# A change to a kernel

A Trainium2 kernel in raw Bass. Each change is traced through the code before it is run; then its result is given, and at the end why.

## The inputs

From the reference program:

~~~python
kernel_name = 'mk_adaln_d1_jaxref_r2_58bae6'
_drawn_inputs = setup_inputs
def setup_inputs(seed: int=0):
    np.random.seed(seed)
    _w = jnp.asarray
    def _L0_attn_setup():
        import jax, jax.numpy as jnp
        import numpy as np
        B, T, D, H = (4, 512, 512, 16)
        key = jax.random.key(seed)
        ks = jax.random.split(key, 7)
        x = jax.random.normal(ks[0], (B, T, D), dtype=jnp.float32)
        scale = 0.02
        Wq = jax.random.normal(ks[1], (D, D), dtype=jnp.float32) * scale
        Wk = jax.random.normal(ks[2], (D, D), dtype=jnp.float32) * scale
        Wv = jax.random.normal(ks[3], (D, D), dtype=jnp.float32) * scale
        bq = jax.random.normal(ks[4], (D,), dtype=jnp.float32) * scale
        bk = jax.random.normal(ks[5], (D,), dtype=jnp.float32) * scale
        bv = jax.random.normal(ks[6], (D,), dtype=jnp.float32) * scale
        temperature = jnp.ones((H, 1, 1), dtype=jnp.float32)
        return {'x': x, 'Wq': Wq, 'bq': bq, 'Wk': Wk, 'bk': bk, 'Wv': Wv, 'bv': bv, 'temperature': temperature}
    _L0_attn_in = _L0_attn_setup()
    def _L0_ffn_setup():
        import jax, jax.numpy as jnp
        import numpy as np
        CAPACITY_FACTOR = 0.5
        key = jax.random.key(seed)
        ks = jax.random.split(key, 5)
        B, S, D, F = (4, 2048, 512, 2048)
        scale_in = 1.0 / np.sqrt(D)
        scale_ff = 1.0 / np.sqrt(F)
        return {'hidden_states': jax.random.normal(ks[0], (B, S, D), dtype=jnp.float32), 'w_router': jax.random.normal(ks[1], (D,), dtype=jnp.float32) * scale_in, 'W1': jax.random.normal(ks[2], (D, F), dtype=jnp.float32) * scale_in, 'b1': jnp.zeros((F,), dtype=jnp.float32), 'W2': jax.random.normal(ks[3], (F, D), dtype=jnp.float32) * scale_ff, 'b2': jnp.zeros((D,), dtype=jnp.float32)}
    _L0_ffn_in = _L0_ffn_setup()
    _L0_c = _w((lambda *s: np.random.randn(*s).astype(np.float32) * 0.05)(8, 512))
    _L0_wmod = _w((lambda *s: np.random.randn(*s).astype(np.float32) * 0.05)(512, 6 * 512) * 512 ** (-0.5))
    _d = {'L0_attn_x': _L0_attn_in['x'], 'L0_attn_Wq': _L0_attn_in['Wq'], 'L0_attn_bq': _L0_attn_in['bq'], 'L0_attn_Wk': _L0_attn_in['Wk'], 'L0_attn_bk': _L0_attn_in['bk'], 'L0_attn_Wv': _L0_attn_in['Wv'], 'L0_attn_bv': _L0_attn_in['bv'], 'L0_attn_temperature': _L0_attn_in['temperature'], 'L0_ffn_w_router': _L0_ffn_in['w_router'], 'L0_ffn_W1': _L0_ffn_in['W1'], 'L0_ffn_b1': _L0_ffn_in['b1'], 'L0_ffn_W2': _L0_ffn_in['W2'], 'L0_ffn_b2': _L0_ffn_in['b2'], 'L0_c': _L0_c, 'L0_wmod': _L0_wmod}
    _x0 = _d['L0_attn_x']
    _d['L0_attn_x'] = jax.random.normal(jax.random.fold_in(jax.random.key(seed), 1), (8, 1024, 512), dtype=_x0.dtype)
    del _x0
    return _d
def setup_inputs(seed=0):
    import zlib
    import numpy as np
    out = dict(_drawn_inputs(seed))
    spreads = {'L0_attn_temperature': (1.0, 0.6), 'L0_ffn_b1': (0.0, 0.8), 'L0_ffn_b2': (0.0, 0.711)}
    factors = {'L0_attn_Wq': 6.634,
     'L0_attn_bq': 8.0,
     'L0_attn_Wk': 7.442,
     'L0_attn_bk': 8.0,
     'L0_attn_Wv': 7.631,
     'L0_attn_bv': 8.0}
    for name, (base, spread) in spreads.items():
        noise = np.random.default_rng([zlib.crc32(name.encode()), seed]).standard_normal(out[name].shape)
        drawn = base * np.exp(spread * noise) if base else spread * noise
        out[name] = jnp.asarray(drawn.astype(out[name].dtype))
    for name, factor in factors.items():
        out[name] = (out[name] * factor).astype(out[name].dtype)
    return out
~~~

## The kernel

This version passes the check below. Parts that the changes do not touch are left out, as marked.

~~~python
from contextlib import ExitStack
import concourse.bass as bass
from concourse import mybir
P = 128
B, T, D = 8, 1024, 512
H = 16
DH = D // H
F = 2048
KEEP = T // 2
CC = D // P
FC = F // P
HG = P // DH
TG = HG * DH * 2
SUBS = 2
PAIRS = SUBS * (T // P)
GB = T // TG
NG = B * GB
NQ = T // P
WS = 64.0
EPS = 1e-5
SLOTS = 3
PROBS = 8
BIG = 1.0e6
GATE_MIN = 0.25
# ... lines 25 to 33 left out
AHEAD = 2 * SUBS
class Ranks:
    def __init__(self, nc, ctx):
# ... lines 37 to 43 left out
        self.earlier = sb("earlier", [P, P], BF16)
        self.tok_i = sb("tok_i", [P, B * TB], I32)
        self.e_neg = sb("e_neg", [P, B * TB])
        self.tokens = sb("tokens", [P, B * TB, 2])
# ... lines 48 to 50 left out
        self.before = sb("before", [P, TB])
# ... lines 52 to 57 left out
        self.s_const = sem("s_numbers")
# ... lines 59 to 65 left out
def count_before(nc, dve, r, t, count):
    own = t * P
    if t >= 1:
        dve.wait_ge(r.s_cmp, count(COUNTS, 3 * t - 2))
        nc.vector.tensor_scalar(r.cmp_out[:, 0:own], r.srow[:, 0:own], r.s8[:, t:t + 1], 0.0, ALU.is_ge, ALU.add,
                                accum_out=r.before[:, t:t + 1]).then_inc(r.s_cmp, 1)
def count_above(nc, dve, r, t, count):
    own = t * P
    nc.vector.tensor_scalar(r.cmp_out[:, own:T], r.srow[:, own:T], r.s8[:, t:t + 1], 0.0, ALU.is_gt, ALU.add,
# ... lines 75 to 77 left out
    nc.vector.scalar_tensor_tensor(out=r.tie_out[:], in0=r.srow[:, own:own + P], scalar=r.s8[:, t:t + 1],
                                   in1=r.earlier[:], op0=ALU.is_equal, op1=ALU.mult,
                                   accum_out=r.ties[:, t:t + 1]).then_inc(r.s_cmp, 1)
def find_slots(nc, dve, r, tokens_b, count):
    dve.wait_ge(r.s_cmp, count(COUNTS, COUNTS))
    nc.vector.tensor_tensor(r.rank[:], r.above[:], r.ties[:], ALU.add).then_inc(r.s_rank, 1)
    dve.wait_ge(r.s_rank, count(RANK_STEPS, 1))
    nc.vector.tensor_tensor(r.rank[:], r.rank[:], r.before[:], ALU.add).then_inc(r.s_rank, 1)
    dve.wait_ge(r.s_rank, count(RANK_STEPS, 2))
    nc.vector.tensor_scalar(r.drop[:], r.rank[:], float(KEEP), BIG, ALU.is_ge, ALU.mult).then_inc(r.s_rank, 1)
    dve.wait_ge(r.s_rank, count(RANK_STEPS, 3))
    nc.vector.tensor_copy(r.tok8[:], tokens_b)
    nc.vector.scalar_tensor_tensor(out=r.slot[:], in0=r.rank[:], scalar=r.first[:, 0:1], in1=r.drop[:],
                                   op0=ALU.add, op1=ALU.add).then_inc(r.s_slot, 1)
    nc.vector.tensor_scalar(r.first[:], r.first[:], float(KEEP), None, ALU.add).then_inc(r.s_rank, 1)
# ... lines 93 to 97 left out
def block_phases(nc, x, w_qkv, b_qkv, temperature, w_router, w_ffn, c, w_mod, out, h_rows, mod_rows, sel_rows, score_rows, r):
# ... lines 99 to 101 left out
    W1, b1, W2, b2 = w_ffn
    out_rows = out.rearrange("b t d -> (b t) d")
    sel_b = sel_rows.rearrange("(b k s) w -> b s k w", b=B, s=P)
    x_g = x.rearrange("b (g s h d t) c -> (b g) h t d s c", g=GB, s=SUBS, h=2, t=2)
    out_g = out.rearrange("b (g s h d t) c -> (b g) h t d s c", g=GB, s=SUBS, h=2, t=2)
    h_g = h_rows.rearrange("(n s h d t) c -> n h t d s c", n=NG, s=SUBS, h=2, t=2)
    with ExitStack() as ctx:
# ... lines 109 to 114 left out
        W_LEN, H_LEN, S_LEN, KV_LEN = 2 * CC * D, 2 * CC * 2 * P, 2 * HG * 2 * D, 4 * D
# ... lines 116 to 125 left out
        temp_all = sb("temp_all", [P, H], F32)
        temp_col = sb("temp_col", [P, GB], F32)
# ... lines 128 to 133 left out
        xt = [room3[:, (i + 1) // 2, 2 * ((i + 1) % 2):2 * ((i + 1) % 2) + 2, :] for i in range(3)] + [sb("xt3", [P, SUBS, D], F32)]
        xhat = room3[:, 0, 0:2, :]
        stats1 = sb("stats1", [P, SUBS, 6], F32)
        mv1 = sb("mv1", [P, SUBS, 2], F32)
        var1 = sb("var1", [P, SUBS], F32)
        nmean1 = sb("nmean1", [P, SUBS], F32)
        rstd1 = sb("rstd1", [P, SUBS], F32)
# ... lines 141 to 144 left out
        stacks = [room2[:, 0:S_LEN].rearrange("p (k h n) -> p k h n", k=2, h=HG), sb("stacks1", [P, 2, HG, 2 * D], F16)]
        qT = [sb(f"qT{i}", [P, CC, 2 * P], F32) for i in range(2)]
        qn = sb("qn", [P, 2, 2, 2, DH], F32)
# ... lines 148 to 151 left out
        x2 = [sb(f"x2_{i}", [P, SUBS, D], F32) for i in range(2)]
        stats2 = sb("stats2", [P, SUBS, 6], F32)
        mv2 = sb("mv2", [P, SUBS, 2], F32)
        var2 = sb("var2", [P, SUBS], F32)
        nmean2 = sb("nmean2", [P, SUBS], F32)
        rstd2 = sb("rstd2", [P, SUBS], F32)
        hbuf = sb("hbuf", [P, 2, SUBS, D], F32)
        base = sb("base", [P, 2, SUBS, D], F32)
# ... lines 160 to 162 left out
        cT = sb("cT", [P, CC, DH], F32)
        first_sb = sb("first_sb", [P, D // 2], F32)
        one_row = sb("one_row", [P, 1], F32)
        mod_b = base[:, 0, 0]
        sign, size = hbuf[0:2 * DH, 0, 0], hbuf[0:2 * DH, 0, 1]
        acc = pb("acc", [P, D])
        sc = pb("sc", [P, SLOTS, 2 * D])
# ... lines 170 to 173 left out
        b1_col = sb("b1_col", [P, FC], F32)
# ... lines 175 to 191 left out
        ff2 = [sc[:, 1 + k // 2, (k % 2) * D:(k % 2 + 1) * D] for k in range(KT)]
        ff = [sc[:, 0, k * D:(k + 1) * D] for k in range(2)]
        aux = [pj[:], acc[:]]
        s_stage = [sem(f"s_stage{i}") for i in range(8)]
        s_b = sem("s_b")
# ... lines 197 to 220 left out
        s_bk = sem("s_bk")
        s_rt = sem("s_rt")
# ... lines 223 to 232 left out
        s_modst = sem("s_modst")
        s_stk = [[[sem(f"s_stk{k}{i}{s}") for s in range(SUBS)] for i in range(2)] for k in range(2)]
# ... lines 235 to 237 left out
        s_const = sem("s_const")
        s_v = sem("s_v")
        s_wsplit = sem("s_wsplit")
# ... lines 241 to 243 left out
        s_mod = sem("s_mod")
        s_modc = sem("s_modc")
        s_modv = sem("s_modv")
# ... lines 247 to 250 left out
        s_tok = sem("s_tok")
        s_temp = sem("s_temp")
        s_bias = sem("s_bias")
        v_hi = sem("v_hi")
        s_one = sem("s_one")
# ... lines 256 to 267 left out
        kv_evac = sem("kv_evac")
# ... lines 269 to 277 left out
        qn_done = sem("qn_done")
        pv_done = sem("pv_done")
        acc_free = sem("acc_free")
# ... lines 281 to 295 left out
        LATE_MODS = ((2, 0), (5, 3), (4, 1), (3, 2))
        UNITS = 2 * PAIRS
        RING = UNITS + 1
        T_AT = 20
        LAG = 4
# ... lines 301 to 307 left out
        def pair_no(b, g, p):
            return b * (GB * PAIRS) + (g * PAIRS + p + 1)
        def slot(g, v):
            return sc[:, (g * RING + v) % SLOTS, :]
        assert GB * RING % SLOTS == 0 and GB * UNITS % PROBS == 0
        ALL_PAIRS = NG * PAIRS + LAG
# ... lines 314 to 317 left out
        KEPT_FROM = (FC - CC, FC - CC - 1)
        def nth(n, per, off):
            return n * per + off
        def only(per, off):
# ... lines 322 to 328 stand in the diff
        def _(sp):
            for i in range(2):
                sp.sem_inc(s_st[i], 16)
            def load_x(i, n):
                for h2 in range(2):
                    for t in range(2):
                        at = DH * (2 * h2 + t)
                        sp.dma_start(xt[i][at:at + DH], x_g[n, h2, t]).then_inc(s_x[i], 16)
# ... lines 337 to 342 left out
            sp.dma_start(bk_stage, bk.partition_broadcast(P)).then_inc(s_bk, 16)
            sp.dma_start(temp_all[:], temperature.rearrange("h a b -> (h a b)").partition_broadcast(P)).then_inc(s_bk, 16)
# ... lines 345 to 348 left out
            with nc.allow_non_contiguous_dma(reason="512 biases, once"):
# ... lines 350 to 353 left out
            sp.dma_start(router_row[:], w_router.partition_broadcast(P)).then_inc(s_rt, 16)
            def replicate(m_par, k, split_count, heads=range(HG)):
                src, parts = ((k16, (0, 0, 1, 1)), (v16, (0, 1, 0, 1)))[k]
                sp.wait_ge(kv_split, split_count)
                for hq in heads:
                    for blk in range(P // DH):
                        sp.dma_start(stacks[m_par][DH * blk:DH * (blk + 1), k, hq, :],
                                     src[DH * hq:DH * (hq + 1), parts[blk], :]).then_inc(s_stk[k][m_par][hq // 2], 16)
            def store_rows(n, par):
                for h2 in range(2):
                    for t in range(2):
                        at = DH * (2 * h2 + t)
                        sp.dma_start(h_g[n, h2, t], hbuf[at:at + DH, par]).then_inc(s_st[par], 16)
                        sp.dma_start(out_g[n, h2, t], base[at:at + DH, par]).then_inc(s_st[par], 16)
            sp.wait_ge(s_wsplit, 4)
            replicate(0, 0, 2, range(HG // 2))
# ... lines 370 to 381 stand in the diff
                with nc.allow_non_contiguous_dma(reason="4 byte scores, a few thousand in all"):
                    sp.dma_start(score_rows[k].rearrange("(t p) -> p t", p=P), scores[:, bass.ds(k * TB + AHEAD, TB)]).then_inc(s_sc, 16)
            def load_scores(bat):
                sp.dma_start(r.srow[:], score_rows[bat].partition_broadcast(P)).then_inc(r.s_srow, 16)
            def load_kept(n):
                with nc.allow_non_contiguous_dma(reason="number and weight of 512 tokens"):
# ... lines 388 to 397 left out
                sp.dma_start(stage[:, j % 2], src).then_inc(s_stage[j], 16)
            def body(b, last):
                ahead = [number(b * GB + g + 3 if g + 3 < GB else ((b + 1) % B) * GB + (g + 3) % GB) for g in range(GB)]
                before = [number(b * GB + g - 1 if g >= 1 else ((b + B - 1) % B) * GB + GB - 1) for g in range(GB)]
# ... lines 402 to 407 stand in the diff
                        sp.wait_ge(s_sc, 16 * (B - 1))
                        load_scores(0)
                    if last and g == GB - 1:
                        load_kept(0)
# ... lines 412 to 427 left out
                    if g == 0:
                        for j in range(1, 4):
                            sp.dma_start(rows[:, j, :], mod_rows[b, j].partition_broadcast(P)).then_inc(s_rows, 16)
# ... lines 431 to 436 left out
            sp.wait_ge(pv_done, ALL_PAIRS)
            sp.dma_start(b2_row, b2.partition_broadcast(P)).then_inc(s_b, 16)
            sp.dma_start(gb_row[:, 0], mod_rows[0, 3].partition_broadcast(P)).then_inc(s_gb[0], 16)
            for j in range(4, 7):
                load_weights(j)
            for n in ORDER:
# ... lines 443 to 453 left out
                if n + 1 < B:
                    if n >= 1:
                        sp.wait_ge(s_gbb2, n)
                    sp.dma_start(gb_row[:, (n + 1) % 2], mod_rows[n + 1, 3].partition_broadcast(P)).then_inc(s_gb[(n + 1) % 2], 16)
# ... lines 458 to 463 left out
        def _(pe):
            def scores_of(b, g, p, h2):
                v = ring_at(p, h2)
                hq, i = 2 * (p // NQ) + h2, p % NQ
                pe.wait_ge(slot_free, freed(b, g, v))
                for half in range(2):
                    mm = nc.tensor.matmul(slot(g, v)[:, half * D:(half + 1) * D],
                                          stacks[g % 2][:, 0, hq, i * P:(i + 1) * P],
                                          stacks[g % 2][:, 1, hq, half * D:(half + 1) * D], start=True, stop=True)
                mm.then_inc(score_pe, 1)
            def kv_slice(par, kk, dst=pj[:], parts=False):
                w, p = (wk16, wv16)[kk // 2], kk % 2
                terms = [(cc, a, z) for cc in range(CC) for a, z in ((0, 0), (1, 0), (0, 1))]
                for t, (cc, a, z) in enumerate(terms):
                    if parts and t % 3 == 0:
                        pe.wait_ge(h_part, cc + 1)
                    mm = nc.tensor.matmul(dst, hT16[par][:, a, cc, p * P:(p + 1) * P], w[:, z, cc, :],
# ... lines 481 to 483 left out
                mm.then_inc(kv_pe, 1)
            def q_slice(par, s, dst=pj[:]):
                for ci in range(2):
                    co = 2 * s + ci
                    terms = [(cc, a, z) for cc in range(CC) for a, z in ((0, 0), (1, 0), (0, 1))]
                    for t, (cc, a, z) in enumerate(terms):
                        mm = nc.tensor.matmul(dst[:, ci * 2 * P:(ci + 1) * 2 * P],
# ... lines 491 to 494 left out
                mm.then_inc(q_pe, 1)
            def transposes(dst):
                for cc in range(CC):
                    for s in range(SUBS):
                        mm = nc.tensor.transpose(dst[:, (cc * SUBS + s) * P:(cc * SUBS + s + 1) * P],
                                                 xhat[:, s, cc * P:(cc + 1) * P], ident[:])
                mm.then_inc(t_pe, 1)
            def whole(piece):
                for _ in piece:
                    pass
            def products(p):
                i = p % NQ
                for h2 in range(2):
                    for half in range(2):
                        at = DH * (2 * h2 + half)
                        mm = nc.tensor.matmul(acc[at:at + DH, :], qn[:, (p // 2) % 2, p % 2, h2, :],
                                              probs[:, (2 * p + h2) % PROBS, half * D:(half + 1) * D],
                                              start=(i == 0), stop=(i == NQ - 1))
                return mm
            pe.wait_ge(s_id, 2)
            pe.wait_ge(s_c, 16)
            for cc in range(CC):
                mm = nc.tensor.transpose(pj[:, cc * B:(cc + 1) * B], c_sb[:, cc * P:(cc + 1) * P], ident[0:B, 0:B])
            mm.then_inc(s_ct, 1)
            def first_modulation(cc):
                pe.wait_ge(s_wa[cc], 16)
                for i in range(4):
                    mm = nc.tensor.matmul(first_ps[DH * i:DH * (i + 1), :], cT[:, cc, :], wa_stage[:, cc, i * (D // 2):(i + 1) * (D // 2)],
                                          start=(cc == 0), stop=(cc == CC - 1))
                mm.then_inc(s_mod, 1)
            def late_modulation(cc):
                pe.wait_ge(s_wb[cc], 16)
# ... lines 527 to 533 stand in the diff
                whole(kv_slice(0, kk, kv_first[kk], kk == 0))
            pe.wait_ge(s_ctc, 1)
            for cc in range(CC):
                first_modulation(cc)
            pe.wait_ge(s_first, 1)
            for k in range(2):
                mm = nc.tensor.transpose(first_t[:, k * P:(k + 1) * P], first_sb[:, k * P:(k + 1) * P], ident[:])
            mm.then_inc(s_ct, 1)
            pe.wait_ge(s_xhat, 1)
            transposes(sc[:, 2, :])
            pe.wait_ge(acc_free, 1)
            for s in range(SUBS):
                nc.tensor.matmul(acc[:], ident[:], xhat[:, s, :], start=True, stop=True)
            for kk in range(4):
                keys_or_values(kk)
            pe.wait_ge(kv_evac, 2)
            pe.wait_ge(s_wsplit, 6)
            whole(q_slice(0, 0, q_first[0]))
            whole(q_slice(0, 1, q_first[1]))
# ... lines 553 to 564 stand in the diff
                for kt in range(KT):
                    mm = nc.tensor.transpose(dst[:, kt * P:(kt + 1) * P], hs[n % 2][:, kt, cc * P:(cc + 1) * P], ident[:])
                mm.then_inc(ft_pe, 1)
            def body(b, last):
                for g in range(GB):
                    n4 = b * (GB * 4) + 4 * (g + 1)
                    n2 = b * (GB * 2) + 2 * (g + 1)
                    nxt = (g + 1) % 2
                    end = last and g == GB - 1
                    for p in range(PAIRS):
                        if p % NQ == 0:
# ... lines 576 to 585 stand in the diff
                                cc = KEPT_AT.index(p)
                                if cc == 0:
                                    pe.wait_ge(q_evac, 2 * NG)
                                else:
                                    pe.wait_ge(ft_lo, cc)
                                transpose_kept(0, cc, aux[0])
                        elif p < 12:
                            if p % 3 == 0:
# ... lines 594 to 596 left out
                                else:
                                    pe.wait_ge(kv_evac, n4 + p // 3)
# ... lines 599 to 604 left out
                        elif p % 2 == 0:
                            if p == 12:
                                pe.wait_ge(kv_evac, n4 + 4)
# ... lines 608 to 620 left out
            for p in range(PAIRS, PAIRS + LAG):
                pe.wait_ge(qn_done, B * (GB * PAIRS // 2) + (p - PAIRS) // 2 + 1)
                products(p - LAG).then_inc(pv_done, 1)
            def ff1(n, f):
# ... lines 625 to 631 left out
                for t, (cc, a, z) in enumerate(terms):
                    if f == 0 and t % 3 == 0:
                        pe.wait_ge(ft_lo, nth(n, CC, cc + 1))
                    mm = nc.tensor.matmul(ff[f % 2], w1_16[:, z, cc, f * P:(f + 1) * P], fT16[n % 2][a][:, cc, :],
                                          start=(t == 0), stop=(t == len(terms) - 1))
                mm.then_inc(ff1_pe, 1)
            def ff2_of(n, f, kts=range(KT)):
# ... lines 639 to 641 left out
                for kt in kts:
                    if n and f == 0:
                        pe.wait_ge(acc_out, nth(n - 1, KT, kt + 1))
                    for t, (a, z) in enumerate(((0, 0), (0, 1), (1, 0))):
                        mm = nc.tensor.matmul(ff2[kt], g16[:, nth(n, FC, f) % 3, a, kt * P:(kt + 1) * P], w2_16[:, z, f, :],
                                              start=(f == 0 and t == 0), stop=(f == FC - 1 and t == 2))
                    if f == FC - 1:
                        mm.then_inc(ff2_pe, 1)
            for n in ORDER:
                for f in range(FC):
# ... lines 652 to 657 left out
                    if n + 1 < B and 0 <= cc < CC:
                        if n == 0 and cc == 1:
                            pe.wait_ge(acc_free, 2 * NG + 1)
# ... lines 661 to 667 left out
        def _(act):
            act.dma_start(c_sb, c).then_inc(s_c, 16)
            act.wait_ge(s_const, 1)
            nc.scalar.activation(warm[:], warm[:], ACT.Exp).then_inc(slot_free, 1)
            act.wait_ge(s_ct, 1)
# ... lines 673 to 683 stand in the diff
                    act.wait_ge(kv_split, free)
                nc.scalar.activation(kv32[kk % 2][:], src, ACT.Identity,
                                     scale=tempw_col[:, g:g + 1] if kk < 2 else 1.0 / WS).then_inc(kv_evac, 1)
            def evac_t(src, count, parts=False):
                act.wait_ge(t_pe, count)
                for cc in range(CC):
                    a = nc.scalar.activation(hT32[:, cc, :].rearrange("q (t h d) -> q h t d", t=2, h=HG),
                                             src[:, cc * 2 * P:(cc + 1) * 2 * P].rearrange("q (h t d) -> q h t d", t=2, h=HG),
                                             ACT.Identity, bias=mod_now[:, CC + cc:CC + cc + 1], scale=mod_now[:, cc:cc + 1])
# ... lines 693 to 695 left out
            def evac_q(par, s, count, src=pj[:]):
                act.wait_ge(q_pe, count)
                for ci in range(2):
                    cc = 2 * s + ci
                    a = nc.scalar.activation(qT[par][:, cc, :], src[:, ci * 2 * P:(ci + 1) * 2 * P], ACT.Identity,
                                             bias=bq_col[:, cc:cc + 1], scale=1.0 / WS)
                a.then_inc(q_evac, 1)
            def exp_unit(b, g, p, h2, entries=1):
                u = 2 * p + h2
                act.wait_ge(max_done, unit_no(b, g, u))
                if h2 == 0:
                    act.wait_ge(pv_done, pair_no(b, g, p))
                nc.scalar.activation(probs[:, u % PROBS, :], slot(g, ring_at(p, h2)), ACT.Exp,
                                     bias=nmax[:, u % PROBS:u % PROBS + 1],
# ... lines 710 to 715 stand in the diff
            act.wait_ge(s_w[2], 16)
            act.wait_ge(s_wsplit, 4)
            nc.scalar.activation(wq16[:, 0], w_stage[2], ACT.Identity, scale=WS).then_inc(s_wsplit, 1)
            act.wait_ge(kv_split, 4)
            for blk in range(P // DH):
                act.dma_start(stacks[0][DH * blk:DH * (blk + 1), 1, 0, :], v16[0:DH, blk % 2, :]).then_inc(s_stk[1][0][0], 16)
            act.wait_ge(s_in, 2 * 16)
            for i in range(2):
# ... lines 724 to 732 stand in the diff
                act.wait_ge(s_stage[j], 16)
                if j % 2 == 0:
                    dst = w1_16[:, 0, :, k * D:(k + 1) * D]
                else:
                    dst = w2_16[:, 0, 4 * k:4 * (k + 1), :]
                nc.scalar.activation(dst, stage[:, j % 2], ACT.Identity, scale=WS).then_inc(w_hi, 1)
            def kept_high(n, cc, src):
                act.wait_ge(ft_pe, nth(n, CC, cc + 1))
                nc.scalar.activation(fT16[n % 2][0][:, cc, :], src, ACT.Identity).then_inc(ft_hi, 1)
            def body(b, last):
                for g in range(GB):
                    n4 = b * (GB * 4) + 4 * (g + 1)
# ... lines 745 to 750 stand in the diff
                        if (p == 13 or p == 15) and not end:
                            evac_q((g + 1) % 2, (p - 13) // 2, n2 + (p - 13) // 2 + 1)
                        if last and g == 1 and p == 2:
                            act.wait_ge(s_dot, 2 * (NG - 3) + 1)
                            nc.scalar.activation(r.e_neg[:, 0:LAST * TB], scores[:, AHEAD:AHEAD + LAST * TB], ACT.Exp, scale=-1.0).then_inc(s_exps, 1)
                        if end and p == 3:
                            for k in range(2):
                                for s in range(SUBS):
# ... lines 759 to 766 left out
                        if 2 * p + 2 == T_AT and not no_entry:
                            if g == 2:
                                nc.scalar.activation(mod_now[:], mod_table[:, b + 1, :], ACT.Identity).then_inc(s_now, 1)
# ... lines 770 to 778 left out
            act.wait_ge(s_b, 16)
            HIGH_AT = {2: 3, 4: 4, 6: 5, 7: 6, 9: 7}
            for n in ORDER:
                for f in range(FC):
# ... lines 783 to 786 left out
                    nc.scalar.activation(g32[:, f % 2, :], ff[f % 2], ACT.Gelu_apprx_tanh, bias=b1_col[:, f:f + 1],
# ... lines 788 to 797 left out
        def _(dve):
            nc.vector.memset(warm[:], 0.0).then_inc(s_const, 1)
            nc.vector.memset(minus_half[:], -0.5).then_inc(s_const, 1)
# ... lines 801 to 804 left out
            nc.vector.memset(one_row[:], 0.0).then_inc(s_one, 1)
            dve.wait_ge(s_one, 1)
            nc.vector.memset(one_row[2 * DH:3 * DH], 1.0).then_inc(s_one, 1)
            nc.vector.memset(rsum[:], 1.0)
            nc.vector.memset(qT[1][:], 0.0)
            nc.vector.memset(qn[:], 0.0).then_inc(qn_done, 1)
            nc.vector.memset(acc[:], 0.0).then_inc(acc_free, 1)
            dve.wait_ge(s_ce, 1)
            nc.vector.tensor_scalar(c_exp[:], c_exp[:], 1.0, None, ALU.add).then_inc(s_v, 1)
            dve.wait_ge(s_v, 1)
            nc.vector.reciprocal(c_exp[:], c_exp[:]).then_inc(s_v, 1)
            dve.wait_ge(s_v, 2)
            nc.vector.tensor_tensor(cT[:, :, 0:B], pj[:, 0:CC * B].rearrange("p (c b) -> p c b", c=CC), c_exp[:], ALU.mult).then_inc(s_ctc, 1)
# ... lines 818 to 823 left out
            def aggregate(count):
                wait_alone(s_bn1, count * 2)
                for s in range(SUBS):
                    st = nc.vector.bn_aggr(mv1[:, s, :], stats1[:, s, :])
                st.then_inc(s_agg1, 1)
            for s in range(SUBS):
# ... lines 830 to 833 left out
            for m, add in ((1, 1.0), (0, 0.0)):
                now = mod_now[:, (1 - m) * CC:(2 - m) * CC].rearrange("p (h k) -> p h k", h=2)
                last = nc.vector.tensor_scalar(now, cols[:, m, :, :, 0], add, None, ALU.add)
            last.then_inc(s_now, 1)
            for m, add in ((1, 1.0), (0, 0.0)):
                part = slice((1 - m) * CC, (2 - m) * CC)
                after = mod_table[:, B, part].rearrange("p (h k) -> p h k", h=2)
                nc.vector.tensor_scalar(after, cols[:, m, :, :, B - 1], add, None, ALU.add)
                for h in range(2):
                    table = mod_table[:, 0:B, (1 - m) * CC + 2 * h:(1 - m) * CC + 2 * h + 2].rearrange("p b k -> p k b")
                    last = nc.vector.tensor_scalar(table, cols[:, m, h, :, 0:B], add, None, ALU.add)
            last.then_inc(s_table, 1)
            def split_w(k, w16):
                dve.wait_ge(s_w[k], 16)
                nc.vector.tensor_scalar(w16[:, 0], w_stage[k], WS, None, ALU.mult).then_inc(s_wsplit, 1)
                dve.wait_ge(s_wsplit, 2 * k + 1)
                nc.vector.scalar_tensor_tensor(out=w16[:, 1], in0=w_stage[k], scalar=WS, in1=w16[:, 0],
                                               op0=ALU.mult, op1=ALU.subtract).then_inc(s_wsplit, 1)
            split_w(0, wk16)
            dve.wait_ge(s_temp, 1)
            nc.vector.tensor_scalar(tempw_col[:], temp_col[:], 1.0 / WS, None, ALU.mult).then_inc(s_bias, 1)
            for g in range(GB):
                last = nc.vector.tensor_scalar(k_bias[:, g, :], bk_stage, temp_col[:, g:g + 1], None, ALU.mult)
            last.then_inc(s_bias, 1)
            dve.wait_ge(s_xhat, 1)
            for s in range(SUBS):
# ... lines 860 to 864 left out
            def value_piece(kk):
                dve.wait_ge(kv_split, kk - 1)
                dve.wait_ge(kv_pe, kk + 1)
                dve.wait_ge(kv_evac, kk)
                nc.vector.scalar_tensor_tensor(out=kv32[kk % 2], in0=kv_first[kk], scalar=1.0 / WS, in1=v_bias[:],
                                               op0=ALU.mult, op1=ALU.add).then_inc(kv_evac, 1)
                dve.wait_ge(kv_evac, kk + 1)
                part = v16[:, :, (kk - 2) * D:(kk - 1) * D]
                nc.vector.tensor_copy(part[:, 0], kv32[kk % 2]).then_inc(v_hi, 1)
# ... lines 874 to 899 stand in the diff
                                               accum_out=scores[:, bass.ds(b * (2 * GB) + 2 * g + s + SUBS, 1)]).then_inc(s_dot, 1)
            def gated(b, g, s):
                dve.wait_ge(pv_done, pair_no(b, g, s * NQ + NQ - 1) + LAG)
                if g == 0 and s == 0:
                    dve.wait_ge(s_ga, b * 16 + 16)
                nc.vector.tensor_tensor(x2[g % 2][:, s, :], acc[:], rows[:, 0, :], ALU.mult).then_inc(acc_free, 1)
# ... lines 906 to 908 left out
            def aggregate2(b, g):
                wait_alone(s_bn2, b * (2 * GB) + 2 * (g + 1))
                for s in range(SUBS):
                    st = nc.vector.bn_aggr(mv2[:, s, :], stats2[:, s, :])
                st.then_inc(s_agg2, 1)
            def q_over_sums(b, g, quad):
                par, p = quad % 2, 2 * quad
                s, i = p // NQ, p % NQ
# ... lines 917 to 919 left out
                    dve.wait_ge(q_evac, b * (2 * GB) + 2 * (g + 1))
                dve.wait_ge(inv_done, b * (GB * PAIRS // 2) + g * (PAIRS // 2) + quad + 2)
                at = (i // CC) * P + s * 2 * DH
                nc.vector.tensor_tensor(
# ... lines 924 to 936 stand in the diff
                dve.wait_ge(s_tok, 2 * count)
                nc.vector.reciprocal(r.tokens[:, part, 1], r.e_neg[:, part]).then_inc(s_tok, 1)
            def low_part(j):
                k = j // 2
# ... lines 941 to 945 left out
                nc.vector.scalar_tensor_tensor(out=lo, in0=stage[:, j % 2], scalar=WS, in1=hi, op0=ALU.mult,
# ... lines 947 to 953 left out
            def rank_first(g, p):
# ... lines 955 to 967 left out
                if g == 1 and p == 5:
                    weights(slice(0, LAST * TB), 1)
# ... lines 970 to 973 left out
                if g == 2 and p == 4:
                    dve.wait_ge(s_tok, 3)
                    find_slots(nc, dve, r, r.tokens[:, 0:TB, :], only)
            def body(b, last):
                for g in range(GB):
                    load = not (last and g >= GB - 3)
                    end = last and g == GB - 1
                    for p in range(PAIRS):
                        row_max(b, g, p, 0)
                        if end and p == 2:
                            numbers(0)
                        if end and p - 2 in KEPT_AT[:CC - 1]:
                            kept_low(0, KEPT_AT.index(p - 2), aux[0])
                        if p == 3:
                            gated(b, g - 1, 1)
# ... lines 989 to 997 stand in the diff
                        if p == 7:
                            aggregate2(b, g)
                        if (p == 9 or p == 13) and load:
                            if p == 9:
# ... lines 1002 to 1012 left out
                        if end and p == PAIRS - 1:
# ... lines 1014 to 1017 left out
            q_over_sums(B, -1, PAIRS // 2 - 1)
# ... lines 1019 to 1021 left out
            def count_tile(n, t):
# ... lines 1023 to 1030 left out
                if t == TB - 1:
                    find_slots(nc, dve, r, r.tokens[:, n * TB:(n + 1) * TB, :], count)
            def update_parts(n):
                par = n % 2
                if n == 0:
                    for i in range(2):
                        dve.wait_ge(s_st[i], 128 * (NG // 2 + i) + 16)
                    dve.wait_ge(s_b, 32)
                dve.wait_ge(s_gb[par], 16 * (n // 2 + 1))
                nc.vector.tensor_tensor(gb_b2[:], gb_row[:, par], b2_row, ALU.mult).then_inc(s_gbb2, 1)
                for kt in range(KT):
                    nc.vector.tensor_scalar(y[par][:, kt, :], gb_row[:, par], kept[:, par, kt, 1:2], None, ALU.mult).then_inc(y_gates, 1)
                dve.wait_ge(s_gbb2, n + 1)
                dve.wait_ge(s_gbs[par], 16 * KT * (n // 2 + 1))
                for kt in range(KT):
                    nc.vector.scalar_tensor_tensor(out=bs[par][:, kt, :], in0=gb_b2[:], scalar=kept[:, par, kt, 1:2],
                                                   in1=bs[par][:, kt, :], op0=ALU.mult, op1=ALU.add).then_inc(y_base, 1)
            def update_scaled(n, kt):
# ... lines 1049 to 1051 left out
                nc.vector.scalar_tensor_tensor(out=y[par][:, kt, :], in0=ff2[kt], scalar=1.0 / WS, in1=y[par][:, kt, :],
                                               op0=ALU.mult, op1=ALU.mult).then_inc(acc_out, 1)
            def update_added(n, kt):
# ... lines 1055 to 1057 left out
                nc.vector.tensor_tensor(y[par][:, kt, :], y[par][:, kt, :], bs[par][:, kt, :], ALU.add).then_inc(y_done, 1)
            LOW_AT = {2: 2, 4: 3, 5: 4, 7: 5, 9: 6, 10: 7}
            TILES_AT = {0: (0, 1), 1: (2, 3), 2: (4,), 3: (5, 6), 4: (7,)}
            for n in ORDER:
                for f in range(FC):
# ... lines 1063 to 1072 left out
                    if n == 0:
                        if f in LOW_AT and f <= 2:
                            low_part(LOW_AT[f])
                        if f == 5:
                            for s in range(SUBS):
# ... lines 1078 to 1083 left out
                        if f == 9:
                            dve.wait_ge(s_hm, B * (3 * GB) + 2)
                            for s in range(SUBS):
# ... lines 1087 to 1089 left out
                        if f == 12:
                            weights(slice(LAST * TB, B * TB), 2)
# ... lines 1092 to 1106 left out
        def _(pool):
# ... lines 1108 to 1111 left out
            pool.wait_ge(s_const, 2)
            nc.gpsimd.memset(scores[:], 0.0)
            nc.gpsimd.memset(r.earlier[:], 1.0).then_inc(r.s_const, 1)
            pool.wait_ge(r.s_const, 1)
            for j in range(P // DH):
                h2, t = j // 2, j % 2
                rows_j = slice(DH * j, DH * (j + 1))
                nc.gpsimd.iota(r.tok_i[rows_j], pattern=[[P, B * TB]], base=2 * DH * h2 + t, channel_multiplier=2)
                part = r.earlier[rows_j].rearrange("q (h t d) -> q h t d", h=2, t=2)
                last = nc.gpsimd.affine_select(out=part, in_=part, compare_op=ALU.is_gt, fill=0.0, base=2 * DH * h2 + t,
                                               pattern=[[-2 * DH, 2], [-1, 2], [-2, DH]], channel_multiplier=2)
            last.then_inc(r.s_const, 1)
            pool.wait_ge(r.s_const, 2)
# ... lines 1125 to 1130 left out
            def normed(dst, src, mv, var, nmean, rstd, s_agg, s_var, s_r, s_out, count):
                wait_alone(s_agg, count)
                nc.gpsimd.tensor_scalar(nmean[:], mv[:, :, 0], -1.0, None, ALU.mult)
                nc.gpsimd.tensor_scalar(var[:], mv[:, :, 1], EPS, None, ALU.add).then_inc(s_var, 1)
# ... lines 1135 to 1137 left out
                for s in range(SUBS):
                    last = nc.gpsimd.tensor_scalar(dst[:, s, :], src[:, s, :], nmean[:, s:s + 1], rstd[:, s:s + 1], ALU.add, ALU.mult)
                last.then_inc(s_out, 1)
            def split_hT(par, count, evacuated):
                wait_alone(*evacuated)
                nc.gpsimd.tensor_scalar(hT16[par][:, 0], hT32[:], 1.0, 1.0, ALU.mult, ALU.mult).then_inc(s_hi, 1)
                pool.wait_ge(s_hi, count)
                nc.gpsimd.tensor_tensor(hT16[par][:, 1], hT32[:], hT16[par][:, 0], ALU.subtract).then_inc(s_ht, 1)
            def split_kv(g, kk, count, own):
                dst = (k16, v16)[kk // 2][:, :, (kk % 2) * D:(kk % 2 + 1) * D]
                row = k_bias[:, g, :] if kk < 2 else v_bias[:]
                pool.wait_ge(kv_evac, count)
                nc.gpsimd.tensor_tensor(kv32[kk % 2][:], kv32[kk % 2][:], row, ALU.add).then_inc(kv_bias, 1)
                wait_alone(kv_bias, own)
                nc.gpsimd.tensor_scalar(dst[:, 0], kv32[kk % 2][:], 1.0, 1.0, ALU.mult, ALU.mult).then_inc(kv_hi, 1)
# ... lines 1153 to 1157 left out
            for cc in range(CC):
                pool.wait_ge(t_part, cc + 1)
                nc.gpsimd.tensor_scalar(hT16[0][:, 0, cc], hT32[:, cc], 1.0, 1.0, ALU.mult, ALU.mult).then_inc(h_hi, 1)
# ... lines 1161 to 1171 left out
            def residual(b, g):
                x2_b = x2[(g + 1) % 2]
                pool.wait_ge(acc_free, b * (GB * SUBS) + g * SUBS + 2)
                nc.gpsimd.tensor_tensor(x2_b[:], x2_b[:], xt[(g + 3) % 4][:], ALU.add).then_inc(x2_done, 1)
# ... lines 1176 to 1179 left out
            def times_row(dst, a, row, op, done):
                nc.gpsimd.tensor_tensor(dst, a, rows[:, row:row + 1, :].broadcast_to([P, SUBS, D]), op).then_inc(s_hm, 1)
                pool.wait_ge(s_hm, done)
            def h_times(b, g):
# ... lines 1184 to 1187 left out
                times_row(h, h, 1, ALU.mult, b * (3 * GB) + 3 * g + 1)
            def h_plus(b, g):
                h = hbuf[:, (g + 1) % 2]
                times_row(h, h, 2, ALU.add, b * (3 * GB) + 3 * g + 2)
            def base_times(b, g):
                par = (g + 1) % 2
                times_row(base[:, par], hbuf[:, par], 3, ALU.mult, b * (3 * GB) + 3 * g + 3)
            def base_plus(b, g):
                par = (g + 1) % 2
# ... lines 1197 to 1203 stand in the diff
                par = n % 2
                wait_alone(s_ids, n + 1)
                for kt in range(KT):
                    nc.gpsimd.indirect_dma_start(hs[par][:, kt, :], None, src,
# ... lines 1208 to 1212 left out
            def body(b, last):
                for g in range(GB):
                    n4 = b * (GB * 4) + 4 * (g + 1)
                    n3 = b * GB + g + 3
# ... lines 1217 to 1222 stand in the diff
                        normed_x((g + 2) % 4, n3)
                    behind_qn(b, g, 1)
                    if end:
                        gather_h(0, h_rows[0:T])
# ... lines 1227 to 1259 left out
            wait_alone(pv_done, ALL_PAIRS)
# ... lines 1261 to 1287 left out
def bass_adaln_block(nc, x, Wq, bq, Wk, bk, Wv, bv, temperature, w_router, W1, b1, W2, b2, c, wmod, out):
    h_rows = nc.dram_tensor("h_rows", (B * T, D), F32, kind="Internal").ap()
    mod_rows = nc.dram_tensor("mod_rows", (B, 4, D), F32, kind="Internal").ap()
    sel_rows = nc.dram_tensor("sel_rows", (B * KEEP, 2), F32, kind="Internal").ap()
    score_rows = nc.dram_tensor("score_rows", (B, T), F32, kind="Internal").ap()
    with ExitStack() as ctx:
        r = Ranks(nc, ctx)
        block_phases(nc, x, (Wq, Wk, Wv), (bq, bk, bv), temperature, w_router, (W1, b1, W2, b2), c, wmod, out, h_rows, mod_rows,
# ... lines 1296 to 1313 left out
~~~

## The check

Each version is built for the chip and then run in the instruction-level simulator with its race detector on. The run must end, and the outputs must be finite and agree with the reference within bounds. A version can fail by a data race, a semaphore race, a deadlock, NaN or inf, wrong values, a read of memory that it has not written, or a refusal by the build. The simulator fills memory that was never written with NaN and refuses most reads of bytes that still belong to an earlier tile. The race detector takes semaphore waits and drains, with what follows from them, as order. Queue order serves between TensorE's matmuls and transposes, except in the row-tile case below; on another engine it does not order a compute instruction's write after an earlier compute instruction's read, whatever the distance. It also counts as data races, when nothing orders them, two engines on one PSUM bank and 32-partition quadrant, reads included; two matmuls from different row tiles of one tiling mode into one bank and quadrant; and two Pool instructions in which different Q7 cores both read or both write the same 16 partitions, the cores being counted from each operand's start partition. A wait on an engine's compute instruction covers its earlier compute instructions. Most reads of SBUF or PSUM bytes last written under another tensor's name are refused, padding included.

## Change 1, to the kernel above

~~~diff
--- before.py
+++ after.py
@@ -322,7 +322,7 @@
             return off
         first_ps = sc[:, 0, 0:D // 2]
         first_t = sc[:, 0, D:D + 2 * P]
-        late_ps = sc[:, 1, 0:D]
+        late_ps = acc[:]
         kv_first = [pj[:], sc[:, 1, D:2 * D], sc[:, 0, 0:D], acc[:]]
         q_first = [pj[:], sc[:, 1, D:2 * D]]
         @block.sync
@@ -370,12 +370,13 @@
             replicate(0, 1, 4, range(1, HG // 2))
             replicate(0, 0, 2, range(HG // 2, HG))
             replicate(0, 1, 4, range(HG // 2, HG))
-            sp.wait_ge(s_modv, 1)
-            for i, (_, row) in enumerate(LATE_MODS):
-                sp.dma_start(mod_rows[:, row], mod_b[DH * i:DH * i + B]).then_inc(s_modst, 16)
-            with nc.allow_non_contiguous_dma(reason="2048 biases, once"):
-                sp.dma_start(b1_col[:], b1.rearrange("(f p) -> p f", p=P)).then_inc(s_b, 16)
-            sp.wait_ge(s_modst, 4 * 16)
+            def store_modulation():
+                sp.wait_ge(s_modv, 1)
+                for i, (_, row) in enumerate(LATE_MODS):
+                    sp.dma_start(mod_rows[:, row], mod_b[DH * i:DH * i + B]).then_inc(s_modst, 16)
+                with nc.allow_non_contiguous_dma(reason="2048 biases, once"):
+                    sp.dma_start(b1_col[:], b1.rearrange("(f p) -> p f", p=P)).then_inc(s_b, 16)
+                sp.wait_ge(s_modst, 4 * 16)
             def number(e):
                 return e if isinstance(e, int) else sp.snap(e)
             def store_scores(k):
@@ -402,6 +403,8 @@
                 batch_before = number((b + B - 1) % B)
                 for g in range(GB):
                     if g == 0:
+                        if b == 0:
+                            store_modulation()
                         sp.wait_ge(acc_free, b * (GB * SUBS) + 2)
                         sp.dma_start(rows[:, 0, :], mod_rows[b, 0].partition_broadcast(P)).then_inc(s_ga, 16)
                     if last and g == 0:
@@ -527,7 +530,7 @@
                 for i, (j, _) in enumerate(LATE_MODS):
                     mm = nc.tensor.matmul(late_ps[DH * i:DH * (i + 1), :], cT[:, cc, :], wb_stage[cc][:, (j - 2) * D:(j - 1) * D],
                                           start=(cc == 0), stop=(cc == CC - 1))
-                mm.then_inc(s_mod, 1)
+                return mm
             def keys_or_values(kk):
                 if kk % 2 == 0:
                     pe.wait_ge(s_wsplit, 2 + kk)
@@ -553,12 +556,7 @@
             pe.wait_ge(t_part, CC)
             pe.wait_ge(s_xhat, 2)
             transposes(sc[:, 2, :])
-            for cc in range(CC):
-                late_modulation(cc)
             pe.wait_ge(s_table, 1)
-            pe.wait_ge(qn_done, 1)
-            pe.wait_ge(kv_evac, 4)
-            products(NQ)
             def transpose_kept(n, cc, dst):
                 if cc == 0:
                     pe.wait_ge(s_gh[n % 2], 16 * KT * (n // 2 + 1))
@@ -576,10 +574,18 @@
                             for k in range(2):
                                 pe.wait_ge(s_stk[k][g % 2][p // NQ], stk_count(b, g))
                         scores_of(b, g, p, 0)
-                        pe.wait_ge(qn_done, b * (GB * PAIRS // 2) + g * (PAIRS // 2) + p // 2 + 1)
-                        if p in (LAG, LAG + NQ):
-                            pe.wait_ge(acc_free, b * (GB * SUBS) + g * SUBS + (p - LAG) // NQ + 2)
-                        products((p - LAG) % PAIRS).then_inc(pv_done, 1)
+                        if b == 0 and g == 0 and p < LAG:
+                            if p == 0:
+                                pe.wait_ge(kv_evac, 4)
+                                pe.wait_ge(acc_free, 1)
+                            late_modulation(p).then_inc(pv_done, 1)
+                        else:
+                            if b == 0 and g == 0 and p == LAG:
+                                pe.wait_ge(s_modc, 1)
+                            pe.wait_ge(qn_done, b * (GB * PAIRS // 2) + g * (PAIRS // 2) + p // 2 + 1)
+                            if p in (LAG, LAG + NQ):
+                                pe.wait_ge(acc_free, b * (GB * SUBS) + g * SUBS + (p - LAG) // NQ + 2)
+                            products((p - LAG) % PAIRS).then_inc(pv_done, 1)
                         scores_of(b, g, p, 1)
                         if end:
                             if p in KEPT_AT:
@@ -673,11 +679,6 @@
             nc.scalar.activation(c_exp[:], pj[:, 0:CC * B].rearrange("p (c b) -> p c b", c=CC), ACT.Exp, scale=-1.0).then_inc(s_ce, 1)
             act.wait_ge(s_mod, CC)
             nc.scalar.activation(first_sb[:], first_ps, ACT.Identity).then_inc(s_first, 1)
-            act.wait_ge(s_bk, 2 * 16)
-            for hq in range(HG):
-                part = slice(DH * hq, DH * (hq + 1))
-                a = nc.scalar.activation(temp_col[part], temp_all[part].rearrange("p (g q) -> p q g", q=HG)[:, hq], ACT.Identity)
-            a.then_inc(s_temp, 1)
             def evac_kv(g, kk, count, free, src=pj[:]):
                 act.wait_ge(kv_pe, count)
                 if free is not None:
@@ -710,6 +711,11 @@
                                      accum_out=rsum[:, (u // 4) % 2, u % 4:u % 4 + 1]).then_inc(slot_free, entries)
             act.wait_ge(s_now, 1)
             evac_t(sc[:, 2, :], 1, parts=True)
+            act.wait_ge(s_bk, 2 * 16)
+            for hq in range(HG):
+                part = slice(DH * hq, DH * (hq + 1))
+                a = nc.scalar.activation(temp_col[part], temp_all[part].rearrange("p (g q) -> p q g", q=HG)[:, hq], ACT.Identity)
+            a.then_inc(s_temp, 1)
             act.wait_ge(s_bias, 2)
             for kk in range(2):
                 evac_kv(0, kk, kk + 1, None, kv_first[kk])
@@ -724,9 +730,6 @@
                 evac_q(0, i, i + 1, q_first[i])
             act.wait_ge(s_ht, 1)
             evac_t(sc[:, 2, :], 2).then_inc(t_evac, 1)
-            act.wait_ge(s_mod, 2 * CC)
-            act.wait_ge(s_one, 2)
-            nc.scalar.activation(mod_b, late_ps, ACT.Identity, bias=one_row[:, 0:1]).then_inc(s_modc, 1)
             nc.scalar.activation(warm[:], warm[:], ACT.Identity).then_inc(slot_free, SLOTS - 1)
             def high_part(j):
                 k = j // 2
@@ -745,6 +748,10 @@
                     n2 = b * (GB * 2) + 2 * (g + 1)
                     end = last and g == GB - 1
                     for p in range(PAIRS):
+                        if b == 0 and g == 0 and p == LAG - 1:
+                            act.wait_ge(pv_done, LAG)
+                            act.wait_ge(s_one, 2)
+                            nc.scalar.activation(mod_b, late_ps, ACT.Identity, bias=one_row[:, 0:1]).then_inc(s_modc, 1)
                         exp_unit(b, g, p, 0)
                         if p < 12 and p % 3 == 2 and not end:
                             evac_kv((g + 1) % GB, p // 3, n4 + p // 3 + 1, n4 + p // 3 - 1)
@@ -874,26 +881,28 @@
                 dve.wait_ge(v_hi, kk - 1)
                 dve.wait_ge(kv_split, kk)
                 nc.vector.tensor_tensor(part[:, 1], kv32[kk % 2], part[:, 0], ALU.subtract).then_inc(kv_split, 1)
-            value_piece(2)
             dve.wait_ge(s_wsplit, 5)
             nc.vector.scalar_tensor_tensor(out=wq16[:, 1], in0=w_stage[2], scalar=WS, in1=wq16[:, 0],
                                            op0=ALU.mult, op1=ALU.subtract).then_inc(s_wsplit, 1)
+            value_piece(2)
             value_piece(3)
             def row_max(b, g, p, h2):
                 u = 2 * p + h2
                 dve.wait_ge(score_pe, unit_no(b, g, u))
                 nc.vector.tensor_reduce(nmax[:, u % PROBS:u % PROBS + 1], slot(g, ring_at(p, h2)), AX.X, ALU.max,
                                         negate=True).then_inc(max_done, 1)
-            dve.wait_ge(s_wsplit, 6)
-            dve.wait_ge(s_modc, 1)
-            gates = mod_b[0:2 * DH]
-            nc.vector.tensor_scalar(sign, gates, 0.0, 2.0, ALU.is_ge, ALU.mult).then_inc(s_v, 1)
-            nc.vector.scalar_tensor_tensor(out=size, in0=gates, scalar=-1.0, in1=gates, op0=ALU.mult, op1=ALU.max).then_inc(s_v, 1)
-            dve.wait_ge(s_v, 4)
-            nc.vector.tensor_scalar(sign, sign, -1.0, None, ALU.add).then_inc(s_v, 1)
-            dve.wait_ge(s_v, 5)
-            nc.vector.scalar_tensor_tensor(out=gates, in0=size, scalar=GATE_MIN, in1=sign,
-                                           op0=ALU.max, op1=ALU.mult).then_inc(s_modv, 1)
+            def clamp_gates(step):
+                gates = mod_b[0:2 * DH]
+                if step == 0:
+                    dve.wait_ge(s_modc, 1)
+                    nc.vector.tensor_scalar(sign, gates, 0.0, 2.0, ALU.is_ge, ALU.mult).then_inc(s_v, 1)
+                    nc.vector.scalar_tensor_tensor(out=size, in0=gates, scalar=-1.0, in1=gates, op0=ALU.mult, op1=ALU.max).then_inc(s_v, 1)
+                else:
+                    dve.wait_ge(s_v, 4)
+                    nc.vector.tensor_scalar(sign, sign, -1.0, None, ALU.add).then_inc(s_v, 1)
+                    dve.wait_ge(s_v, 5)
+                    nc.vector.scalar_tensor_tensor(out=gates, in0=size, scalar=GATE_MIN, in1=sign,
+                                                   op0=ALU.max, op1=ALU.mult).then_inc(s_modv, 1)
             def dot_router(s, b, g):
                 nc.vector.scalar_tensor_tensor(out=dot_out[:, s], in0=hbuf[:, (g + 1) % 2, s, :], scalar=1.0, in1=router_row[:],
                                                op0=ALU.mult, op1=ALU.mult,
@@ -924,13 +933,13 @@
                     qn[:, par], qT[g % 2][:, i % CC:i % CC + 2, at:at + 2 * DH].rearrange("p c (h j) -> p c h j", j=DH),
                     rinv[:, par, :].rearrange("p (c h) -> p c h", c=2).unsqueeze(3).broadcast_to([P, 2, 2, DH]),
                     ALU.mult).then_inc(qn_done, 1)
+            dve.wait_ge(r.s_const, 2)
+            nc.vector.tensor_copy(r.tokens[:, :, 0], r.tok_i[:]).then_inc(s_tok, 1)
+            dve.wait_ge(s_wsplit, 6)
             dve.wait_ge(s_xhat, 2)
             for s in range(SUBS):
                 stats_of_x(2, s, 64)
             aggregate(3)
-            dve.wait_ge(s_rt, 16)
-            dve.wait_ge(r.s_const, 2)
-            nc.vector.tensor_copy(r.tokens[:, :, 0], r.tok_i[:]).then_inc(s_tok, 1)
             def weights(part, count):
                 dve.wait_ge(s_exps, count)
                 nc.vector.tensor_scalar(r.e_neg[:, part], r.e_neg[:, part], 1.0, None, ALU.add).then_inc(s_tok, 1)
@@ -989,9 +998,13 @@
                         if p == 11:
                             gated(b, g, 0)
                         row_max(b, g, p, 1)
+                        if b == 0 and g == 0 and p in (4, 5):
+                            clamp_gates(p - 4)
                         if p % 2 == 0:
                             q_over_sums(b, g - (p == 0), (p // 2 - 1) % (PAIRS // 2))
                         if p == 1:
+                            if b == 0 and g == 0:
+                                dve.wait_ge(s_rt, 16)
                             dot_router(1, b, g - 1)
                         if p == 5 or p == 7:
                             stats_of_x2(b, g, (p - 5) // 2)
@@ -1197,7 +1210,6 @@
                 nc.gpsimd.tensor_tensor(base[:, par], base[:, par], x2[par][:], ALU.add).then_inc(post_done, 1)
             def behind_qn(b, g, j):
                 wait_alone(qn_done, b * (GB * PAIRS // 2) + g * (PAIRS // 2) + j + 2)
-            pool.wait_ge(s_modst, 4 * 16)
             for k in range(2):
                 pool.wait_ge(s_stk[k][0][1], 128)
             def gather_h(n, src):
@@ -1217,6 +1229,8 @@
                     nxt = (g + 1) % GB
                     prep = not (last and g >= GB - 2)
                     end = last and g == GB - 1
+                    if b == 0 and g == 1:
+                        pool.wait_ge(s_modst, 4 * 16)
                     behind_qn(b, g, 0)
                     if prep:
                         pool.wait_ge(t_pe, b * GB + g + 2)
~~~

### Trace

1. Hunks in order.
- `late_ps` goes from `sc[:, 1, 0:D]` to `acc[:]`.
- SP: the gate store becomes `store_modulation()`, called in body at b = 0, g = 0 (s_modv, s_modst, s_b).
- PE: `late_modulation` returns `mm` and no longer increments s_mod; its four calls, `products(NQ)` and three waits leave the prologue. They re-enter body at b = 0, g = 0, p = 0..3 in place of `products`, incrementing pv_done; p = 4 gains a wait on s_modc.
- ACT: the temp_col copies move behind the first `evac_t`; the `mod_b` activation moves to body p = 3, behind pv_done 4.
- DVE: `value_piece(2)` follows the wq split; the gate clamp becomes `clamp_gates` at p = 4 and 5; the tokens copy and the s_wsplit, s_rt waits move.
- Pool: the s_modst wait moves to b = 0, g = 1.

2. Can `acc` take the modulation at p = 0? Its earlier content is `kv_first[3] = acc[:]`, read by DVE `value_piece(3)`, which increments kv_evac to 4. PE has `pe.wait_ge(kv_evac, 4)` before `late_modulation(0)`. The memset of acc precedes through acc_free 1. Four matmuls per cc go to the column quadrants DH*i with `start=(cc == 0)`; each quadrant is cleared once and then accumulated over cc = 0..3. Only those matmuls write acc during p = 0..3, since the `products` branch is the else. The PE side stands.

3. The kv_evac wait now follows `scores_of(0,0,0,0)`. Could that score overwrite `kv_first[2] = sc[:, 0, 0:D]` before DVE reads it? The score comes after waits on s_stk[k][0][0] for both k. The k = 1 copies are issued after kv_split 4, and the last two steps of kv_split come from `value_piece(2)` and `value_piece(3)`, each after its own read. Those reads precede the score. The bank `sc` slot 1 half 1 and slot 2 are read by ACT before `then_inc(slot_free, SLOTS - 1)`.

4. pv_done counts: p = 0..3 give 1..4, as before. ACT `exp_unit` with h2 = 0 waits for p + 1: 1, 2, 3, 4, all given by the PE's first half of the pair. At p = 3 ACT waits for 4 before exp unit 6. PE at p = 3 needs a slot for unit 6, whose previous holder in a three-slot ring is about unit 3, already behind. No cycle arises there.

5. PE at p = 4 (`p == LAG`): waits s_modc 1, qn_done 3, then `acc_free >= 0 + 0 + 0 + 2`. The first product has i = 0, so start=True overwrites the modulation. Thus the PE write comes after the ACT read (s_modc) and after the DVE read (acc_free 2). PE is ordered against both readers.

6. Who reads acc between late_modulation(3) and that p = 4 product? Two engines do.
- ACT at p = 3: `act.wait_ge(pv_done, LAG)`, `act.wait_ge(s_one, 2)`, then the activation with input `late_ps`, that is acc, all 128 partitions.
- DVE at p = 3: `if p == 3: gated(b, g - 1, 1)`, so gated(0, -1, 1). Its wait is `pair_no(0, -1, 15) + LAG` = (-16 + 15 + 1) + 4 = 4. The s_ga wait needs g == 0 and s == 0 and does not fire. Then `tensor_tensor(x2[...], acc[:], rows[:, 0, :], ALU.mult)` reads acc, all partitions.
Both start on the same event, pv_done = 4.

7. Is there an order between the two reads by another path?
- DVE after ACT? Before gated, DVE issues row_max(0,0,3,0), waiting score_pe for unit 6. That score waits on slot_free from earlier exps (unit 3 or thereabouts). The `mod_b` activation sits on ACT after exp unit 5 and before exp unit 6, so no slot_free that unit 6's score needs lies behind it. DVE's wait on s_modc is in `clamp_gates(0)` at p = 4, later than gated.
- ACT after DVE? ACT has run exp units up to 5, so it knows max_done of 6 row maxima. gated comes after the seventh (unit 6) on DVE. s_one is an early memset, and ACT has no acc_free wait on the printed path here.
So neither read is ordered with the other. The Trainium skill's PSUM page says ScalarE read with VectorE read in one bank and quadrant raises a collision, with reads returning wrong data; the check counts reads. acc is one [P, 512] fp32 tile, 2 KiB, one bank, and both accesses cover all four quadrants.

8. Before the change ACT read slot 1 of sc and gated read acc, different banks. The old order also put a `dve.wait_ge(s_modc, 1)` before body, and that wait is what left DVE.

9. Values: would acc's new content hurt gated(0, -1, 1)? It formerly held zeros and now holds modulation. The result belongs to block -1, stored to the rows of the last block, which `before` names, and to scores column 1, below AHEAD = 4. It is a dummy, finite if rows is, and the rows of the last block are overwritten later. What fills rows beforehand is left out.

10. Buffers for the clamp: mod_b = base[:, 0, 0] and sign, size in hbuf parity 0. In g = 0 Pool works on parity (0 + 1) % 2 = 1. Parity 0 starts at g = 1, behind the new `pool.wait_ge(s_modst, 4 * 16)`, which covers the DMA reads of mod_b and, through s_modv, the DVE writes. s_v reaches 4 then 5 in `clamp_gates`, as before.

11. SP: blocks on s_modv until DVE p = 5, having first met body. It formerly blocked on acc_free 2 here, given at p = 3; DVE p = 4 and 5 need scores from stacks[0], whose replicate calls are already issued. s_modst is waited for before rows is loaded. No deadlock shows.

12. Temp move: ACT's first `evac_t` needs s_now and t_pe; DVE gives s_now before it waits s_temp, and PE's transposes need xhat and PE's earlier waits (s_id, s_c, s_ctc, s_wa, s_first), none of them behind s_temp. The s_wsplit 5 that DVE now waits for before `value_piece(2)` comes from ACT after s_wsplit 4 and two evac_kv, none needing kk = 2. Router_row is waited for at p = 1 before `dot_router(1, ...)`; the s = 0 call is left out.

13. How body is called for b = 0 is left out; `b == 0` is taken as a Python number there.

14. The main finding is step 7: at b = 0, g = 0, p = 3 ACT and DVE both read acc's bank after the same pv_done value, with nothing between them. It lies on every schedule, and it comes early in the run. A bank conflict reported as a data race is the forecast.

Verdict before the run: it fails with a data race (chance of passing: 6 in 100).

### Result

The version failed with a data race.

~~~text
PsumBankConflict: PSUM bank conflict (core 0): Activation READ(acc) and the earlier DVE READ(acc) both use PSUM bank 0, partitions 0-31, and nothing orders them: the earlier instruction is DVE instruction #65 and engine Activation is only synchronized with DVE instructions through #61.
Prior Instruction I-18745 : DVE TensorTensor wait:S[pv_done]>=4 out=[dt.float32@x2_1_set+512:[[1024, 128], [1, 512]]] in=[dt.float32@acc_set:[[512, 128], [1, 512]], dt.float32@rows_set:[[2048, 128], [1, 512]]] op=AluOpType.mult  update:S[acc_free]++1
Current Instruction I-14856 : ACT Activation wait:S[s_one]>=2 out=[dt.float32@base_set:[[2048, 128], [1, 512]]] in=[dt.float32@acc_set:[[512, 128], [1, 512]], dt.float32@one_row_set:[[1, 128], [1, 1]], 1, 0] func=ActivationFunctionType.Identity  update:S[s_modc]++1
~~~

## Trying a fix

Step 7 found it: DVE's TensorTensor waiting for `pv_done` 4 is `gated(0, -1, 1)`; ACT's current instruction is the `mod_b` activation. Both read `acc`, bank 0. ACT needs `acc_free` 2, the gated read's own increment after the memset's 1; only printed pair affected.

~~~diff
--- before.py
+++ after.py
@@ -751,4 +751,5 @@
                         if b == 0 and g == 0 and p == LAG - 1:
                             act.wait_ge(pv_done, LAG)
+                            act.wait_ge(acc_free, 2)
                             act.wait_ge(s_one, 2)
                             nc.scalar.activation(mod_b, late_ps, ACT.Identity, bias=one_row[:, 0:1]).then_inc(s_modc, 1)
~~~

The gated read completes before ACT reads `acc`, and `s_modc` still holds back the product of p = 4. DVE reaches that read after unit 6's maximum, whose score needs only exps already issued by ACT, so no cycle shows. Later `acc_free` increments follow the counted ones on DVE, so the wait is safe. The remaining risk is a hidden fault in moved code, such as left-out storage of `wb_stage` or the scratch in `hbuf` and `base`. Chance of passing: 72 in 100.

The patched version passed the check.

The pass confirms that `act.wait_ge(acc_free, 2)` separates the two reads and closes no cycle in the simulator; the patched version was not run on a chip. It cures the fault; the `mod_b` activation now runs after the first gated multiply, and so also after unit 6's maximum. The forecast's claim that unit 6's score needs only exps already issued rests on `freed` and `ring_at`, which are left out; the run ended, so no deadlock arose.

## Why change 1 failed

The deciding rule is printed in the check above and in the Trainium skill's PSUM page: two engines must not be on one PSUM bank and 32-partition quadrant unordered, two reads included.

Before the change `late_ps` lay in `sc` slot 1, and `dve.wait_ge(s_modc, 1)` stood ahead of body.

A chip would be exposed too: by the PSUM page, ScalarE and VectorE reads that overlap there raise `PSUM_COLLISION` and mostly return wrong data, here possibly the gates in `mod_b`. Not run.

The trace in hindsight. The forecast was right. Steps 6 and 7 decided it, and the run named exactly their pair.

Step 1 is false in "three waits leave the prologue. They re-enter body". Two leave, `qn_done` 1 and `kv_evac` 4; `s_table` stays. Only the `kv_evac` wait and the modulation calls return, while `products(NQ)` is dropped.

Step 8 is false in "that wait is what left DVE". The wait on `s_modc` stays on DVE, in `clamp_gates(0)` at p = 4, as step 7 says; what was lost is its place ahead of the gated read.

Step 9 is false in "scores column 1". Column 1 comes from `dot_router(1, 0, -1)`; the output of `gated(0, -1, 1)` is scored by `dot_router(1, 0, 0)`, in column 0 + 0 + 1 + 2 = 3. That is still below AHEAD = 4, so the remark that it is a dummy stands.

Step 3 and the ring remark of step 4 lean on `ring_at`, which is left out; step 9 leaves the filling of `rows` open and step 13 the calls of body. The patched version differs from the failing one by one wait, so its pass settles the doubts of steps 9 to 13 for the simulator.

To carry over. When a change moves a PSUM result into a bank that another engine also uses, list every access by a different engine to the same bank and 32-partition quadrants, dummy first-trip reads included, and find the waits that order each pair, since two reads conflict too.
